# A change to a kernel

A Trainium2 kernel in raw Bass. Each change is traced through the code before it is run; then its result is given, and at the end why.

## The inputs

From the reference program:

~~~python
kernel_name = 'mk_recurrent_d1_jaxref_r4_f577cb'
_drawn_inputs = setup_inputs
def setup_inputs(seed: int=0):
    np.random.seed(seed)
    _w = jnp.asarray
    def _L0_attn_setup():
        import jax, jax.numpy as jnp
        import numpy as np
        NUM_HEADS = 16
        key = jax.random.key(seed)
        ks = jax.random.split(key, 5)
        B, S, H = (2, 512, 256)
        scale = 0.02
        return {'x': jax.random.normal(ks[0], (B, S, H), dtype=jnp.float32), 'w_qkv': jax.random.normal(ks[1], (H, 3 * H), dtype=jnp.float32) * scale, 'b_qkv': jax.random.normal(ks[2], (3 * H,), dtype=jnp.float32) * scale, 'w_out': jax.random.normal(ks[3], (H, H), dtype=jnp.float32) * scale, 'b_out': jax.random.normal(ks[4], (H,), dtype=jnp.float32) * scale}
    _L0_attn_in = _L0_attn_setup()
    def _L0_ffn_setup():
        import jax, jax.numpy as jnp
        import numpy as np
        import math
        D_IN = 256
        FEATURES = (1024, 1024, 256)
        BATCH, SEQ = (8, 512)
        def _conn_dense(kernel_bool, x):
            w = jnp.where(kernel_bool, jnp.float32(1.0), jnp.float32(-1.0))
            return x @ w
        key = jax.random.key(seed)
        kx, kk0, kk1, kk2 = jax.random.split(key, 4)
        x = jax.random.normal(kx, (BATCH, SEQ, D_IN), dtype=jnp.float32)
        k0 = jax.random.randint(kk0, (2 * D_IN, FEATURES[0]), 0, 2).astype(jnp.bool_)
        k1 = jax.random.randint(kk1, (FEATURES[0], FEATURES[1]), 0, 2).astype(jnp.bool_)
        k2 = jax.random.randint(kk2, (FEATURES[1], FEATURES[2]), 0, 2).astype(jnp.bool_)
        s0 = jnp.asarray(1.0 / math.sqrt(2 * D_IN), dtype=jnp.float32)
        s1 = jnp.asarray(1.0 / math.sqrt(FEATURES[0]), dtype=jnp.float32)
        s2 = jnp.asarray(1.0 / math.sqrt(FEATURES[1]), dtype=jnp.float32)
        return {'x': x, 'k0': k0, 'k1': k1, 'k2': k2, 's0': s0, 's1': s1, 's2': s2}
    _L0_ffn_in = _L0_ffn_setup()
    _d = {'L0_attn_x': _L0_attn_in['x'], 'L0_attn_w_qkv': _L0_attn_in['w_qkv'], 'L0_attn_b_qkv': _L0_attn_in['b_qkv'], 'L0_attn_w_out': _L0_attn_in['w_out'], 'L0_attn_b_out': _L0_attn_in['b_out'], 'L0_ffn_k0': _L0_ffn_in['k0'], 'L0_ffn_k1': _L0_ffn_in['k1'], 'L0_ffn_k2': _L0_ffn_in['k2'], 'L0_ffn_s0': _L0_ffn_in['s0'], 'L0_ffn_s1': _L0_ffn_in['s1'], 'L0_ffn_s2': _L0_ffn_in['s2']}
    _x0 = _d['L0_attn_x']
    _d['L0_attn_x'] = jax.random.normal(jax.random.fold_in(jax.random.key(seed), 1), (4, 2048, 256), dtype=_x0.dtype)
    del _x0
    return _d
def setup_inputs(seed=0):
    import zlib
    import numpy as np
    out = dict(_drawn_inputs(seed))
    spreads = {}
    factors = {'L0_attn_w_qkv': 6.412,
     'L0_attn_b_qkv': 6.394,
     'L0_attn_w_out': 4.859,
     'L0_attn_b_out': 5.461}
    for name, (base, spread) in spreads.items():
        noise = np.random.default_rng([zlib.crc32(name.encode()), seed]).standard_normal(out[name].shape)
        drawn = base * np.exp(spread * noise) if base else spread * noise
        out[name] = jnp.asarray(drawn.astype(out[name].dtype))
    for name, factor in factors.items():
        out[name] = (out[name] * factor).astype(out[name].dtype)
    return out
~~~

## The kernel

This version passes the check below. Parts that the changes do not touch are left out, as marked.

~~~python
from contextlib import ExitStack
import numpy as np
import concourse.bass as bass
from concourse import mybir
F32 = mybir.dt.float32
F32R = mybir.dt.float32r
U8 = mybir.dt.uint8
ALU = mybir.AluOpType
ACT = mybir.ActivationFunctionType
AX_X = mybir.AxisListType.X
P = 128
B, S, H = 4, 2048, 256
HEADS, HD = 16, 16
EPS = 1e-5
F0 = 1024
CHUNK = 512
TT = CHUNK // P
NCHUNK = B * S // CHUNK
CPB = S // CHUNK
KH = H // P
KF = F0 // P
GH = 4
NG = HEADS // GH
GROUPS = B * NG
GW = GH * HD
VW = 32
DMA = 16
HI, LO = 0, 1
SPLIT = 2
Q_PARTS = (HI, HI, LO)
K_PARTS = (HI, LO, HI)
PARTS = len(Q_PARTS)
DEPTH = HD * PARTS
DEPTH_MAX = DEPTH + SPLIT
HALF = P // 2
HALVES = 2
PAIRS = GH // HALVES
PIECE = 256
PIECES = B * S // PIECE
PPC = CHUNK // PIECE
FPU = 2
USES = KF // FPU
K_SLOTS = CPB + 2
LOADED_EARLY = (3, 2)
COMPUTING = 4
def k_slot(kc, par):
    return kc if kc < 2 else 2 * kc - 2 + par
class Scratch:
    def __init__(self, nc):
        self.qk = nc.dram_tensor("qk_parts", [2, B, CPB, H, SPLIT, CHUNK], F32, kind="Internal").ap()
        self.v = nc.dram_tensor("v_plain", [NCHUNK, P, TT, H], F32, kind="Internal").ap()
        self.xT = nc.dram_tensor("xn_T", [NCHUNK, P, KH, CHUNK], F32, kind="Internal").ap()
        self.gate = nc.dram_tensor("gate", [NCHUNK, P, TT, H], F32, kind="Internal").ap()
        self.oT = nc.dram_tensor("heads_T", [NCHUNK, H, CHUNK], F32, kind="Internal").ap()
        self.sums = nc.dram_tensor("sums", [NCHUNK, HEADS, CHUNK], F32, kind="Internal").ap()
        self.inv = nc.dram_tensor("inv_sums", [NCHUNK, HEADS, CHUNK], F32, kind="Internal").ap()
class Kept:
    def __init__(self, nc, ctx):
        def sb(name, shape, dt=F32):
            return ctx.enter_context(nc.sbuf_tensor("k_" + name, shape, dt))
# ... lines 61 to 71 left out
        self.q_loaded = [ctx.enter_context(nc.semaphore(f"k_q_loaded{c}")) for c in range(CPB)]
        self.k_loaded = [ctx.enter_context(nc.semaphore(f"k_k_loaded{c}")) for c in range(CPB)]
        self.x_loaded = ctx.enter_context(nc.semaphore("k_x_loaded"))
        self.qk_stored, self.v_stored, self.xT_stored = (
            [ctx.enter_context(nc.semaphore(f"k_{name}{n}")) for n in range(2)] for name in ("qk", "v", "xT"))
        self.through = ctx.enter_context(nc.semaphore("k_through"))
        self.stored = ctx.enter_context(nc.semaphore("k_stored"))
def load_parts(sp, scratch, w, dst, parts, g, c, done):
    b, gg = g // NG, g % NG
    for r, part in enumerate(parts):
        src = scratch.qk[w, b, c, gg * GW:(gg + 1) * GW, part]
        src = src.rearrange("(p j d) n -> j d p n", j=HALVES, d=HD)
        for j in range(HALVES):
            row = j * HALF + r * HD
            sp.dma_start(dst[row:row + HD].bitcast(F32), src[j]).then_inc(done, DMA)
def normalise_and_project(nc, block, x, w_qkv, b_qkv, k0, k1, k2, s0, s1, s2, scratch, kept):
    LN_STEPS = 3
    FIRST_LOADS = 2
    VU = TT // 2
    with ExitStack() as ctx:
        def sb(name, shape, dt=F32):
            return ctx.enter_context(nc.sbuf_tensor("a_" + name, shape, dt))
        def pb(name, shape):
            return ctx.enter_context(nc.psum_tensor("a_" + name, shape, F32))
        def sem(name):
            return ctx.enter_context(nc.semaphore("a_" + name))
# ... lines 98 to 111 left out
        xs = [sb(f"xs{n}", [P, TT, H]) for n in range(2)]
# ... lines 113 to 134 left out
        waited = sem("waited")
# ... lines 136 to 147 left out
        QK_STORES = 2 * KH
        x_t = x.rearrange("b s h -> (b s) h")
        def over_chunks(chunk):
            for i in range(NCHUNK):
                chunk(i, i // 2, i % 2, NCHUNK - 1 - i)
        @block.sync
        def _(sp):
            def load_x(j, par):
                src = x_t[j * CHUNK:(j + 1) * CHUNK, :].rearrange("(t p) h -> p t h", p=P)
                sp.dma_start(xs[par][:], src).then_inc(x_loaded[par], DMA)
            load_x(0, 0)
            sp.dma_start(wqkv[:], w_qkv.rearrange("(k p) f -> p k f", p=P)).then_inc(wqkv_loaded, DMA)
# ... lines 160 to 164 left out
            def store_xT(j, par):
                sp.wait_ge(xT_copied, (j + 1) * KH)
                sp.dma_start(scratch.xT[j], xT[par][:]).then_inc(xT_stored[par], DMA)
# ... lines 168 to 195 left out
        def _(pool):
            pool.memset(kept.identity[:], 0.0).then_inc(consts, 1)
            pool.wait_ge(consts, 1)
            pool.affine_select(out=kept.identity[:], in_=kept.identity[:], pattern=[[-1, P]],
                               compare_op=ALU.not_equal, fill=1.0, base=0, channel_multiplier=1).then_inc(consts, 1)
            pool.memset(minus_one[:], -1.0).then_inc(consts, 1)
            for slot in range(K_SLOTS):
# ... lines 203 to 209 left out
            pool.affine_select(out=kept.mask[:, 0:P], in_=kept.mask[:, 0:P], pattern=[[1, P]], compare_op=ALU.is_ge,
                               fill=-3.0e38, base=0, channel_multiplier=-1).then_inc(blank, 1)
            pool.wait_ge(blank, K_SLOTS + CPB + 3)
            pool.sem_inc(kept.through, 1)
        @block.tensor
        def _(pe):
            def turn(j, par):
                pe.wait_ge(xn_ready, (j + 1) * TT)
                if j > 0:
                    pe.wait_ge(xT_copied, j * KH)
                for ft in range(KH):
                    for t in range(TT):
                        mm = pe.transpose(turned[:, ft, t * P:(t + 1) * P], xs[par][:, t, ft * P:(ft + 1) * P],
                                          kept.identity[:])
                    mm.then_inc(turned_ready, 1)
# ... lines 225 to 251 left out
        def _(act):
# ... lines 253 to 261 left out
            def std_of(j):
                act.wait_ge(var_ready, j + 1)
                act.activation(std[:], var[:], ACT.Sqrt).then_inc(std_ready, 1)
            def copy_high(j, par):
                for ft in range(KH):
                    act.wait_ge(turned_ready, j * KH + ft + 1)
                    act.activation(xT_hi[par][:, ft, :], turned[:, ft, :], ACT.Copy).then_inc(xT_high, 1)
            def copy_whole(j, half, par):
                act.wait_ge(xT_stored[par], (half + 1) * DMA)
                for ft in range(KH):
                    act.wait_ge(xT_low, j * KH + ft + 1)
                    act.activation(xT[par][:, ft, :], turned[:, ft, :], ACT.Copy).then_inc(xT_copied, 1)
            def convert(n):
                if n < KH:
                    act.wait_ge(k0_loaded, DMA)
                    act.activation(kept.w0[:, n, :], k0s[:, 0, n, :], ACT.Copy, scale=2.0).then_inc(w0_first, 1)
                elif n < KH + KF:
                    act.wait_ge(k1_loaded, DMA)
                    act.activation(kept.w1[:, n - KH, :], k1s[:, n - KH, :], ACT.Identity, bias=minus_one[:],
                                   scale=2.0).then_inc(w_ready, 1)
                elif n < KH + KF + 2:
                    act.wait_ge(k2_loaded, DMA)
                    four = slice((n - KH - KF) * 4, (n - KH - KF + 1) * 4)
                    act.activation(kept.w2[:, four, :], k2s[:, four, :], ACT.Identity, bias=minus_one[:],
                                   scale=2.0).then_inc(w_ready, 1)
            def chunk(i, half, par, left):
                act.wait_ge(qk_stored[par], (half + 1) * QK_STORES * DMA)
                for m in range(2 * KH):
                    act.wait_ge(qk_ready, i * 2 * KH + m + 1)
                    act.activation(qk_parts[par][:, m, HI, :], qk_ps[:, m], ACT.Identity,
                                   bias=bqk[:, m:m + 1]).then_inc(qk_high, 1)
                if left > 1:
                    std_of(i + 2)
# ... lines 295 to 318 left out
        def _(dve):
            dve.sem_inc(qk_low, 2 * KH)
            def statistics(j, half, par, tokens):
                if tokens[0] == 0:
                    dve.wait_ge(x_loaded[par], (half + 1) * DMA)
                for t in tokens:
                    dve.bn_stats(stats[:, t, :], xs[par][:, t, :]).then_inc(ln_stat, 1)
            def variance(j):
                dve.wait_ge(ln_stat, (j + 1) * TT)
                dve.sem_inc(waited, 1)
                for t in range(TT):
                    dve.bn_aggr(mean_var[:, t, :], stats[:, t, :]).then_inc(ln_aggr, 1)
                dve.wait_ge(ln_aggr, (j + 1) * TT)
                dve.tensor_scalar(var[:], mean_var[:, :, 1], EPS, None, ALU.add).then_inc(var_ready, 1)
            def deviation(j):
                at = j * LN_STEPS
                dve.wait_ge(std_ready, j + 1)
                dve.reciprocal(inv[:], std[:]).then_inc(ln_step, 1)
                dve.wait_ge(ln_step, at + 1)
                dve.tensor_tensor(newton[:], var[:], inv[:], ALU.mult).then_inc(ln_step, 1)
                dve.wait_ge(ln_step, at + 2)
                dve.tensor_tensor(newton[:], newton[:], std[:], ALU.add).then_inc(ln_step, 1)
                dve.wait_ge(ln_step, at + 3)
                dve.reciprocal(inv[:], newton[:]).then_inc(rstd_ready, 1)
                dve.wait_ge(rstd_ready, 2 * j + 1)
                dve.tensor_scalar(rstd[:], inv[:], 2.0, None, ALU.mult).then_inc(rstd_ready, 1)
            def scaled(j, par, tokens):
                dve.wait_ge(rstd_ready, 2 * j + 2)
                for t in tokens:
                    dve.tensor_scalar(xs[par][:, t, :], xs[par][:, t, :], mean_var[:, t, 0:1], rstd[:, t:t + 1],
                                      ALU.subtract, ALU.mult).then_inc(xn_ready, 1)
            def split_x(j, par):
                for ft in range(KH):
                    dve.wait_ge(xT_high, j * KH + ft + 1)
                    dve.tensor_tensor(xT_lo[par][:, ft, :], turned[:, ft, :], xT_hi[par][:, ft, :].bitcast(F32),
                                      ALU.subtract).then_inc(xT_low, 1)
            def chunk(i, half, par, left):
                def low(m):
                    dve.wait_ge(qk_high, i * 2 * KH + m + 1)
                    dve.scalar_tensor_tensor(qk_parts[par][:, m, LO, :], qk_ps[:, m], bqk[:, m:m + 1],
                                             qk_parts[par][:, m, HI, :].bitcast(F32), ALU.add, ALU.subtract
                                             ).then_inc(qk_low, 1)
# ... lines 361 to 377 left out
                if KH <= i < 2 * KH:
                    k = i - KH
                    dve.wait_ge(w0_first, k + 1)
                    dve.scalar_tensor_tensor(kept.w0[:, k, :], k0s[:, 1, k, :], -2.0, kept.w0[:, k, :].bitcast(F32),
                                             ALU.mult, ALU.add).then_inc(w_ready, 1)
            for j in range(2):
                statistics(j, 0, j, range(TT))
# ... lines 385 to 398 left out
            dve.wait_ge(signs, 3)
            dve.tensor_tensor(kept.gate_scale[:, 0:2], scales[:, 0:2], kept.sign[:], ALU.mult).then_inc(signs, 1)
            dve.wait_ge(signs, 4)
            dve.tensor_tensor(kept.gate_scale[:, 2:3], kept.gate_scale[:, 0:1], kept.gate_scale[:, 1:2],
                              ALU.mult).then_inc(signs, 1)
            dve.wait_ge(signs, 5)
            dve.tensor_scalar(kept.gate_scale[:, 2:3], kept.gate_scale[:, 2:3], scales[:, 2:3], 4.0, ALU.mult,
                              ALU.mult).then_inc(signs, 1)
            dve.wait_ge(signs, 6)
            dve.tensor_scalar(kept.gate_scale[:, 3:4], kept.gate_scale[:, 2:3], -1.0, None, ALU.mult).then_inc(signs, 1)
            over_chunks(chunk)
            dve.wait_ge(qk_low, (NCHUNK + 1) * 2 * KH)
            dve.sem_inc(kept.through, 1)
KB = S // P
P_SLOTS = 4
U_SLOTS = 2
SIG_PARTS = 8
PV_LAG, M_LEAD = 2, 21
LEAD, CATCH_UP = 14, 40
FINISH = 9
BANKS = 7
def main_steps():
    out = []
    for c in reversed(range(CPB)):
        first = TT * c
        order = list(range(KB - 1, first + TT - 1, -1)) + [first + 3, first, first + 2, first + 1]
        for n, kb in enumerate(order):
            cols = min(CHUNK, (kb - first + 1) * P)
            out.append((c, kb, cols, n == 0, n == len(order) - 1))
    return out
def max_units():
    return [(pair, ib, kc, max(ib * P, kc * CHUNK))
            for c in reversed(range(CPB)) for kc in range(CPB - 1, c - 1, -1)
            for ib in range(TT * c, TT * (c + 1)) for pair in range(PAIRS)]
STEPS = len(main_steps())
TOTAL = GROUPS * STEPS
def max_step(j):
    if j < LEAD:
        return j - LEAD
    caught_up = CATCH_UP + M_LEAD
    if j < caught_up:
        return int((j - LEAD) * CATCH_UP / (caught_up - LEAD))
    return j - M_LEAD
def pieces_in_order():
    per = PPC * CPB
    last = [PPC * c + k for c in reversed(range(NCHUNK - CPB, NCHUNK)) for k in range(PPC)]
    return list(range(PIECES - per)) + last
def network_uses():
    out = []
    for k in range(PIECES):
        if k == 0:
            out += [("L0", 0, q, 8) for q in range(USES)]
        out += [("L1", k, q, 32) for q in range(USES)]
        if k + 1 < PIECES:
            out += [("L0", k + 1, q, 8) for q in range(USES)]
        out.append(("L2", k, 0, 32))
    return out
COMBINE = (("fetch", 0), ("fetch_heads", 0), ("bias", 2), ("invert", 3), ("spread", 5), ("scale", 7), ("project", 10))
COMBINE_LATE = (("fetch", 0), ("fetch_heads", 0), ("bias", 1), ("invert", 2), ("spread", 3), ("scale", 4),
                ("project", 6))
COMBINE_LAST = COMBINE_LATE[:-1] + (("project", 5),)
def side_events():
    out = [(-LEAD - 1, 3.7, "split_x", 0), (-LEAD - 1, 3.8, "load_bias"), (-LEAD - 1, 3.9, "stored"),
           (4, 1.5, "spread_bias"), (8, 1.0, "fold_bias")]
    for n in range(GROUPS):
        for at, c, what in ((-32, 3, "load_q"), (-31, 3, "load_k"), (-26, 2, "load_q"), (-25, 2, "load_k"),
                            (-14, 1, "load_q"), (-4, 1, "load_k"), (0, 0, "load_q"), (1, 0, "load_k"),
                            (-12, 3, "load_v"), (-8, 2, "load_v"), (-5, 1, "load_v"), (-1, 0, "load_v"),
                            (-9, 3, "place_v"), (-5, 2, "place_v"), (-1, 1, "place_v"), (3, 0, "place_v")):
            if n == 0 and what != "place_v":
                if c in LOADED_EARLY and what != "load_v":
                    continue
                at = min(at, -LEAD - 1)
            out.append((n * STEPS + at, 3.5, what, n, c))
    chunks = [(n * STEPS + 11, n - NG, COMBINE) for n in range(NG, GROUPS - 1)]
    base = (GROUPS - 1) * STEPS
    chunks += [(base, NCHUNK - CPB - 1, COMBINE), (base + 12, NCHUNK - 1, COMBINE_LATE),
               (base + 20, NCHUNK - 2, COMBINE_LATE), (base + 28, NCHUNK - 3, COMBINE_LATE),
               (base + 35, NCHUNK - 4, COMBINE_LAST)]
    for e, (t, i, stages) in enumerate(chunks):
        for n, (what, gap) in enumerate(stages):
            if what in ("bias", "scale", "project"):
                out += [(t + gap + half, 1.0 + 0.001 * n, what, e, i, half) for half in range(2)]
            else:
                out.append((t + gap, 3.7 + 0.001 * n, what, e, i))
    out += [(base + 34, 3.9, "last_weights"), (TOTAL + PV_LAG, 1.0, "last_sums")]
    return out + [(TOTAL + PV_LAG, 2.0 + half, "last_project", half) for half in range(2)]
class Plan:
    STREAM = 2400.0
    ENTER = {"R": 0.207, "F": 0.207, "V": 0.12}
    SEEN, FREED = 0.28, 0.18
    EXP, MAX, MASKED_MAX = (1430.0, 0.119), (960.0, 0.065), (960.0, 0.2)
    ENOUGH = {"F": 5, "V": 4}
    STRETCH, SLACK = 12, 40
    STAY, SOON = 0.25, 0.6
    WAITING = 3
    AHEAD = 2
    def __init__(self):
        self.steps, self.units, self.uses = main_steps(), max_units(), network_uses()
        self.out, self.banks = [], {}
        self.counts, self.last = {"exp": 0, "ring": 0, "f": 0}, {}
        self.clock = {"PE": 0.0, "ACT": 0.0, "DVE": 0.0, "POOL": 0.0}
        self.release = [0.0] * BANKS
        self.mode = None
# ... lines 503 to 512 left out
    def emit(self, what, *args):
        self.out.append((what, *args))
        return len(self.out) - 1
    def reads(self, engine, ready, rate, columns):
        start = max(self.clock[engine], ready + self.SEEN)
        self.clock[engine] = start + rate[1] + columns / rate[0]
        return self.clock[engine] + self.FREED
    def take(self, key, kind):
        bank = min(range(BANKS), key=lambda n: self.release[n])
        self.clock["PE"] = max(self.clock["PE"], self.release[bank])
        self.release[bank] = float("inf")
        self.counts[kind] += 1
        self.banks[key] = (bank, *self.last.get(bank, (None, 0)))
        self.last[bank] = (kind, self.counts[kind])
        return bank
    def enter(self, mode):
        if self.mode != mode:
            self.clock["PE"] += self.ENTER[mode]
            self.mode = mode
    def end_span(self):
        if self.span:
            self.emit("F", *self.span)
            self.span = None
    def step(self):
        if self.scores == 0:
            return min(0, self.maxima // 4 - LEAD)
        if self.scores < 2 * TOTAL:
            return self.scores // 2
        return max(TOTAL, self.products + PV_LAG)
    def later(self, t, place, what, *args):
        self.side.append((t, place, what, *args))
        self.side.sort(key=lambda e: e[:2])
# ... lines 545 to 576 left out
    def network_behind(self):
        total = sum(use[3] for use in self.uses)
        lead = 28 * 11
        if self.scores == 0:
            return lead * min(1.0, self.maxima / (4 * LEAD)) - self.matmuls
        return lead + (total - lead) * min(1.0, self.scores / 2 / (TOTAL - FINISH)) - self.matmuls
    def network_from(self):
        if self.use == len(self.uses):
            return float("inf")
        if self.done > 0:
            return 0.0
        kind, k, q, _ = self.uses[self.use]
        start = min(self.release)
        if kind != "L0" and q == 0:
            start = max(start, self.split_at[self.needed[kind, k] - 1])
        return start
    def scores_from(self):
        t = self.scores // 2
        if t == TOTAL or t >= self.products + P_SLOTS:
            return float("inf")
        g, s = divmod(t, STEPS)
        return self.rows_at.get((g, self.steps[s][0]), float("inf"))
    def maxima_from(self):
        if self.maxima == GROUPS * len(self.units):
            return float("inf")
        t = self.scores // 2 + self.AHEAD if self.scores else float("inf")
        return 0.0 if max_step(self.maxima // 2) <= t else float("inf")
    def products_from(self):
        t = self.products
        return max(self.probs_at[t], self.copied) if t < self.scores // 2 else float("inf")
# ... lines 607 to 609 left out
        c, kb, cols, _, _ = self.steps[s]
# ... lines 611 to 625 left out
        cols = CHUNK - k0 % CHUNK
# ... lines 627 to 636 left out
    def take_products(self):
        g, s = divmod(self.products, STEPS)
        c, _, cols, _, stop = self.steps[s]
        self.emit("PV", g, s)
        self.clock["PE"] += 4 * cols / self.STREAM
        self.products += 1
        if stop:
            self.emit("out", g, c)
            self.copied = self.reads("ACT", self.clock["PE"], self.EXP, CHUNK)
            self.later(self.step() + 1, 0.0, "keep", g, c)
# ... lines 647 to 691 left out
        rows = min(self.scores_from(), self.maxima_from()) <= now
# ... lines 693 to 766 left out
def attend_and_combine(nc, block, x, b_qkv, w_out, b_out, out, scratch, kept):
    steps, units = main_steps(), max_units()
    SCORES = STEPS * GH
# ... lines 770 to 775 left out
    ROWS = HALVES * SPLIT
    NROWS = HALVES * PAIRS * TT
    with ExitStack() as ctx:
        def sb(name, shape, dt=F32):
            return ctx.enter_context(nc.sbuf_tensor("b_" + name, shape, dt))
        def pb(name, shape):
            return ctx.enter_context(nc.psum_tensor("b_" + name, shape, F32))
        def sem(name):
            return ctx.enter_context(nc.semaphore("b_" + name))
# ... lines 785 to 787 left out
        xs = sb("xs", [P, TT, H])
        heads_T = sb("heads_T", [P, KH, CHUNK])
        inv = sb("inv", [P, KH, CHUNK])
        v_in = sb("v_in", [P, CPB, TT, GW])
        part_max = [sb(f"part_max{n}", [P, NROWS, CPB]) for n in range(2)]
        neg_max = sb("neg_max", [P, P])
        max_parts = sb("max_parts", [NROWS, SPLIT, P], F32R)
        sums_T = sb("sums_T", [P, CHUNK])
        x_hi = sb("x_hi", [P, KH, PIECE], F32R)
        x_lo = sb("x_lo", [P, KH, PIECE], F32R)
        u = sb("u", [P, U_SLOTS, FPU, PIECE])
        u0_hi = sb("u0_hi", [P, KF, PIECE], F32R)
        u0_lo = sb("u0_lo", [P, KF, PIECE], F32R)
        u1_hi = sb("u1_hi", [P, KF, PIECE], F32R)
        u1_lo = sb("u1_lo", [P, KF, PIECE], F32R)
        z = sb("z", [P, FPU, H])
        sig = sb("sig", [P, FPU, H])
        gt = sb("gt", [P, FPU, H])
        wo = sb("wo", [P, KH, H])
        bo = sb("bo", [P, H])
        bv = sb("bv", [P, KH])
        sums = sb("sums", [P, HEADS * CHUNK // P])
        gated_bias = inv[:].rearrange("p k n -> p (k n)").rearrange("p (t h) -> p t h", h=H)
        LAST_HEADS = (NG - 1) * GH
        LAST_ROWS = LAST_HEADS * HD - P
        sum_of, wo_last = xf[:, 0, 0:P], xf[:, 1, 0:H]
        bv_wide = heads_T[:, :, 0:P]
        ps = pb("ps", [P, BANKS, CHUNK])
        pv_ps = pb("pv_ps", [P, CHUNK])
        padded = sem("padded")
        q_loaded, k_loaded, x_loaded = kept.q_loaded, kept.k_loaded, kept.x_loaded
        v_loaded = [sem(f"v_loaded{c}") for c in range(CPB)]
        v_placed = sem("v_placed")
        s_ready = sem("s_ready")
        exp_done = sem("exp_done")
        masked = sem("masked")
        pv_done = sem("pv_done")
        out_done = sem("out_done")
        ring_ready, ring_read = sem("ring_ready"), sem("ring_read")
        neg_done = sem("neg_done")
        max_high = sem("max_high")
        max_rows = sem("max_rows")
        o_stored = [sem(f"o_stored{c}") for c in range(CPB)]
        O_STORES = GH + 1
        weights, bv_spread, bias_added = sem("weights"), sem("bv_spread"), sem("bias_added")
        fetched, sums_fetched, heads_fetched = sem("fetched"), sem("sums_fetched"), sem("heads_fetched")
        FETCHES = 2
        gated, bias_done = sem("gated"), sem("bias_done")
        inverted, inv_stored, inv_spread = sem("inverted"), sem("inv_stored"), sem("inv_spread")
        PER = P // HD
        scaled = sem("scaled")
        y_gated, y_ready, y_stored = sem("y_gated"), sem("y_ready"), sem("y_stored")
        last_blank, last_loaded = sem("last_blank"), sem("last_loaded")
        last_summed, last_inverted, last_scaled = sem("last_summed"), sem("last_inverted"), sem("last_scaled")
        last_projected, last_gated = sem("last_projected"), sem("last_gated")
        x_high, x_split = sem("x_high"), sem("x_split")
        f_ready, f_read = sem("f_ready"), sem("f_read")
        u_high, u_split = sem("u_high"), sem("u_split")
        sig_added, sig_done = sem("sig_added"), sem("sig_done")
        gate_done, gate_stored = sem("gate_done"), sem("gate_stored")
        x_t, out_t = (a.rearrange("b s h -> (b s) h") for a in (x, out))
        def chunk_of(c):
            return CPB - 1 - c
        def gate_of(e, half):
            return gt[:] if e == NCHUNK - 1 and half == 1 else gate[:, half * FPU:(half + 1) * FPU]
        def f_bank(use):
            return ps[:, banks["F", use][0]].rearrange("p (t n) -> p t n", t=FPU)
        @block.sync
        def _(sp):
            def tokens(a, i):
                return a[i * CHUNK:(i + 1) * CHUNK, :].rearrange("(t p) h -> p t h", p=P)
            sp.wait_ge(kept.through, COMPUTING)
            uses = 0
            for what, *arg in order:
                if what == "load_q":
                    g, c = arg
                    if g > 0:
                        sp.wait_ge(s_ready, (g - 1) * SCORES + (last_step[c] + 1) * GH)
                    load_parts(sp, scratch, 0, qst[:, c], Q_PARTS, g, c, q_loaded[c])
# ... lines 867 to 880 left out
                elif what == "negmax":
                    g, c = arg
                    uses += 1
                    sp.wait_ge(ring_read, uses)
                    for j in range(HALVES):
                        for part in range(SPLIT):
# ... lines 887 to 906 left out
                elif what == "fetch":
# ... lines 908 to 912 left out
                    rows = slice(0, len(halves) * FPU)
                    sp.dma_start(gate[:, rows], scratch.gate[i, :, rows, :]).then_inc(fetched, DMA)
                    sp.dma_start(xs[:], tokens(x_t, i)).then_inc(fetched, DMA)
                elif what == "fetch_heads":
                    e, i = arg
                    if e < NCHUNK - 1:
                        sp.wait_ge(o_stored[i % CPB], (i // CPB + 1) * NG * O_STORES * DMA)
                        sp.dma_start(sums[:], scratch.sums[i].rearrange("h (j n) -> (h j) n", j=P // HEADS)
                                     ).then_inc(sums_fetched, DMA)
                        sp.dma_start(heads_T[:], scratch.oT[i].rearrange("(k p) n -> p k n", p=P)
                                     ).then_inc(heads_fetched, DMA)
                    else:
                        sp.wait_ge(o_stored[i % CPB], (GROUPS - 1) * O_STORES * DMA)
                        sp.dma_start(sums[0:LAST_HEADS * P // HEADS],
                                     scratch.sums[i, 0:LAST_HEADS].rearrange("h (j n) -> (h j) n", j=P // HEADS)
                                     ).then_inc(sums_fetched, DMA)
                        sp.dma_start(heads_T[:, 0, :], scratch.oT[i, 0:P]).then_inc(heads_fetched, DMA)
                        sp.dma_start(heads_T[0:LAST_ROWS, 1, :], scratch.oT[i, P:P + LAST_ROWS]).then_inc(heads_fetched, DMA)
                elif what == "invert":
                    e, i = arg
                    n = HEADS if e < NCHUNK - 1 else LAST_HEADS
                    sp.wait_ge(inverted, e + 1)
                    sp.dma_start(scratch.inv[i, 0:n].rearrange("h (j n) -> (h j) n", j=P // HEADS),
                                 sums[0:n * P // HEADS]).then_inc(inv_stored, DMA)
                elif what == "spread":
                    e, i = arg
                    sp.wait_ge(inv_stored, (e + 1) * DMA)
                    sp.wait_ge(bias_done, 2 * (e + 1))
                    src = scratch.inv[i].rearrange("(k h) n -> h k n", k=KH)
                    for h in range(PER):
                        n = KH if e < NCHUNK - 1 or PER + h < LAST_HEADS else 1
                        sp.dma_start(inv[h * HD:(h + 1) * HD, 0:n], src[h, 0:n].partition_broadcast(HD)
                                     ).then_inc(inv_spread, DMA)
                elif what == "last_weights":
                    sp.wait_ge(last_blank, 2)
                    for h in range(GH):
                        row = (LAST_HEADS + h) * HD
                        sp.dma_start(wo_last[h * VW:h * VW + HD], w_out[row:row + HD, :]).then_inc(last_loaded, DMA)
                elif what == "last_project":
                    half, = arg
                    rows = slice(half * FPU, (half + 1) * FPU)
                    sp.wait_ge(y_ready, 2 * NCHUNK + half + 1)
                    sp.dma_start(tokens(out_t, NCHUNK - CPB)[:, rows], xs[:, rows]).then_inc(y_stored, DMA)
                elif what == "project":
                    e, i, half = arg
                    uses += 1
                    if half == 1 and e < NCHUNK - 1:
                        sp.wait_ge(y_ready, 2 * (e + 1))
                        sp.dma_start(tokens(out_t, i), xs[:]).then_inc(y_stored, DMA)
                elif what == "load_x":
                    k, = arg
# ... lines 964 to 966 left out
                    src = scratch.xT[r // PPC, :, :, r % PPC * PIECE:(r % PPC + 1) * PIECE]
                    sp.dma_start(xf[:], src).then_inc(x_loaded, DMA)
                elif what == "gate":
                    k, = arg
                    r = pieces[k]
                    if k + 1 == PIECES:
                        continue
                    sp.wait_ge(gate_done, k + 1)
                    sp.dma_start(scratch.gate[r // PPC, :, r % PPC * FPU:(r % PPC + 1) * FPU, :], gt[:]
                                 ).then_inc(gate_stored, DMA)
# ... lines 977 to 982 left out
                elif what == "load_bias":
                    sp.dma_start(wo[:], w_out.rearrange("(k p) f -> p k f", p=P)).then_inc(weights, DMA)
                    sp.dma_start(bo[:], b_out.partition_broadcast(P)).then_inc(weights, DMA)
                    with nc.allow_non_contiguous_dma(reason="one bias per partition"):
                        sp.dma_start(bv[:], b_qkv[2 * H:3 * H].rearrange("(k p) -> p k", p=P)).then_inc(weights, DMA)
            for c in range(CPB):
                sp.wait_ge(o_stored[c], (GROUPS - (c == 0)) * O_STORES * DMA)
            sp.wait_ge(gate_stored, (PIECES - 1) * DMA)
            sp.wait_ge(inv_stored, NCHUNK * DMA)
            sp.wait_ge(y_stored, (NCHUNK + 1) * DMA)
        @block.gpsimd
        def _(pool):
            pool.wait_ge(kept.through, COMPUTING)
            for what, *arg in order:
                if what == "mask":
# ... lines 998 to 1001 left out
                    pool.affine_select(out=at, in_=at, pattern=[[0, GH], [-1, P]], compare_op=ALU.is_ge,
                                       fill=0.0, base=0, channel_multiplier=1).then_inc(masked, 1)
                elif what == "place_v":
                    g, c = arg
# ... lines 1006 to 1018 left out
                elif what == "F":
                    use, split, need, k, kind, q, lo, hi, end = arg
                    if end and kind == "L2":
                        pool.wait_ge(f_read, use + 1)
                        pool.tensor_scalar(sig[:], sig[:], 1.0, 1.0, ALU.mult, ALU.add).then_inc(sig_added, 1)
                    elif end:
                        u_hi, u_lo = (u0_hi, u0_lo) if kind == "L0" else (u1_hi, u1_lo)
# ... lines 1026 to 1031 left out
                elif what == "gate":
                    k, = arg
                    pool.wait_ge(sig_done, (k + 1) * SIG_PARTS)
                    if k > 0:
                        pool.wait_ge(gate_stored, k * DMA)
                    pool.tensor_tensor(gt[:], z[:], sig[:], ALU.mult).then_inc(gate_done, 1)
                elif what == "spread_bias":
                    pool.wait_ge(weights, 3 * DMA)
                    pool.wait_ge(kept.stored, 1)
                    for k in range(KH):
                        pool.tensor_copy(bv_wide[:, k, :], bv[:, k:k + 1].to_broadcast([P, P])).then_inc(bv_spread, 1)
                elif what == "bias":
                    e, i, half = arg
                    rows = slice(half * FPU, (half + 1) * FPU)
                    pool.wait_ge(fetched, (e + 1) * FETCHES * DMA)
                    pool.wait_ge(bias_added, 1)
                    if e == NCHUNK - 1 and half == 1:
                        pool.wait_ge(gate_done, PIECES)
                    pool.tensor_tensor(gated_bias[:, rows], gate_of(e, half), bo[:].unsqueeze(1).to_broadcast([P, FPU, H]),
                                       ALU.mult).then_inc(gated, 1)
                    pool.wait_ge(gated, 2 * e + half + 1)
                    pool.tensor_tensor(xs[:, rows], xs[:, rows], gated_bias[:, rows], ALU.add).then_inc(bias_done, 1)
                elif what == "scale":
                    e, i, k = arg
                    n = P if e < NCHUNK - 1 or k == 0 else LAST_ROWS
                    pool.wait_ge(heads_fetched, (e + 1 + (e == NCHUNK - 1)) * DMA)
                    pool.wait_ge(inv_spread, (e + 1) * PER * DMA)
                    pool.tensor_tensor(heads_T[0:n, k, :], heads_T[0:n, k, :], inv[0:n, k, :], ALU.mult).then_inc(scaled, 1)
                elif what == "last_weights":
                    pool.memset(xf[:], 0.0).then_inc(last_blank, 1)
                    pool.wait_ge(last_blank, 1)
                    at = sum_of.rearrange("p (h w) -> p h w", w=VW)
                    pool.affine_select(out=at, in_=at, pattern=[[-VW, GH], [0, VW]], compare_op=ALU.not_equal, fill=1.0,
                                       base=-HD, channel_multiplier=1).then_inc(last_blank, 1)
        @block.tensor
        def _(pe):
            pe.wait_ge(kept.through, COMPUTING)
            def claimed(use):
                bank, reader, count = banks[use]
                if reader == "exp":
                    pe.wait_ge(exp_done, count)
                elif reader == "ring":
                    pe.wait_ge(ring_read, count)
                elif reader == "f":
                    pe.wait_ge(f_read, count)
                return ps[:, bank]
            for place, (what, *arg) in enumerate(order):
# ... lines 1079 to 1108 left out
                elif what == "PV":
# ... lines 1110 to 1112 left out
                    if s in diagonal:
                        pe.wait_ge(masked, g * len(diagonal) + diagonal.index(s) + 1)
                    if start and g * CPB + chunk_of(c) > 0:
                        pe.wait_ge(out_done, g * CPB + chunk_of(c))
# ... lines 1117 to 1164 left out
                elif what == "last_sums":
# ... lines 1166 to 1168 left out
                    for half in range(2):
                        cols = slice(half * PIECE, (half + 1) * PIECE)
                        pe.matmul(dst[:, cols], sum_of, sums_T[:, cols], start=True, stop=True).then_inc(last_summed, 1)
                elif what == "last_project":
                    half, = arg
# ... lines 1174 to 1181 left out
        def _(act):
            act.wait_ge(kept.through, COMPUTING)
            for place, (what, *arg) in enumerate(order):
                if what == "S":
                    g, s, pair = arg
                    cols = steps[s][2]
                    for half in range(HALVES):
# ... lines 1189 to 1194 left out
                        act.activation(probs[:, s % P_SLOTS, h, 0:cols], ps[:, banks[place, half][0], 0:cols], ACT.Exp,
                                       scale=HD ** -0.5).then_inc(exp_done, 1)
                elif what == "out":
                    g, c = arg
                    n = g * CPB + chunk_of(c)
                    act.wait_ge(pv_done, g * STEPS + last_step[c] + 1)
                    if n > 0:
                        before, times = (c + 1, g + 1) if c + 1 < CPB else (0, g)
                        act.wait_ge(o_stored[before], times * O_STORES * DMA)
                    act.activation(sums_T[:], pv_ps[:], ACT.Copy).then_inc(out_done, 1)
                elif what == "F":
                    use, split, need, k, kind, q, lo, hi, end = arg
                    if not end:
                        continue
                    if kind == "L2":
                        if k > 0:
                            act.wait_ge(gate_done, k)
                        act.wait_ge(f_ready, use + 1)
                        act.activation(sig[:], f_bank(use), ACT.Exp, scale=kept.gate_scale[:, 3:4])
                        act.activation(z[:], f_bank(use), ACT.Identity, scale=kept.gate_scale[:, 2:3]).then_inc(f_read, 1)
                    else:
                        if split >= U_SLOTS:
# ... lines 1217 to 1219 left out
                        act.activation(u[:, split % U_SLOTS], f_bank(use), ACT.Relu,
                                       scale=kept.sign[:, layer:layer + 1]).then_inc(f_read, 1)
        @block.vector
        def _(dve):
# ... lines 1224 to 1226 left out
            def filled(use):
                nonlocal uses
                uses += 1
                dve.wait_ge(ring_ready, uses)
                return ps[:, banks[use][0]]
            for place, (what, *arg) in enumerate(order):
                if what == "M":
                    g, at = arg
                    pair, ib, kc, k0 = units[at]
                    for j in range(HALVES):
                        row = (j * PAIRS + pair) * TT + ib % TT
                        dst, src = part_max[ib // TT % 2][:, row, kc:kc + 1], filled((place, j))[:, 0:CHUNK - k0 % CHUNK]
                        if kc == ib // TT:
                            dve.tensor_tensor_reduce(src, src, mask[:, 0:CHUNK - k0 % CHUNK], 1.0, -3.0e38, ALU.add,
                                                     ALU.max, dst).then_inc(ring_read, 1)
                        else:
                            dve.tensor_reduce(dst, src, AX_X, ALU.max).then_inc(ring_read, 1)
                elif what == "neg":
                    g, c = arg
                    dve.wait_ge(ring_read, uses)
                    dve.tensor_reduce(neg_max[:, 0:NROWS], part_max[c % 2][:, :, c:CPB], AX_X, ALU.max,
                                      negate=True).then_inc(neg_done, 1)
                elif what == "negmax":
# ... lines 1250 to 1252 left out
                    if at > 0:
                        dve.wait_ge(max_rows, at * ROWS * DMA)
                    dve.tensor_copy(max_parts[:, HI, :], src).then_inc(max_high, 1)
                    dve.wait_ge(max_high, at + 1)
                    dve.tensor_tensor(max_parts[:, LO, :], src, max_parts[:, HI, :].bitcast(F32),
                                      ALU.subtract).then_inc(ring_read, 1)
                elif what == "recip":
                    k, part = arg
# ... lines 1261 to 1263 left out
                    flat = sig[:].rearrange("p t h -> p (t h)")[:, cols]
                    dve.reciprocal(flat, flat).then_inc(sig_done, 1)
                elif what == "fold_bias":
                    dve.wait_ge(weights, 3 * DMA)
                    dve.tensor_tensor(bo[:], filled((place, 0))[:, 0:H], bo[:], ALU.add).then_inc(ring_read, 1)
                    dve.wait_ge(ring_read, uses)
                    dve.sem_inc(bias_added, 1)
                elif what == "invert":
                    e, i = arg
                    rows = slice(0, P if e < NCHUNK - 1 else LAST_HEADS * P // HEADS)
                    dve.wait_ge(sums_fetched, (e + 1) * DMA)
                    dve.reciprocal(sums[rows], sums[rows]).then_inc(inverted, 1)
                elif what == "project":
                    e, i, half = arg
                    rows = slice(half * FPU, (half + 1) * FPU)
                    src = filled((place, 0)).rearrange("p (t h) -> p t h", h=H)
                    dve.wait_ge(bias_done, 2 * (e + 1))
                    dve.wait_ge(scaled, KH * (e + 1))
                    dve.tensor_tensor(gated_bias[:, rows], src, gate_of(e, half), ALU.mult).then_inc(ring_read, 1)
                    dve.wait_ge(ring_read, uses)
                    dve.tensor_tensor(xs[:, rows], xs[:, rows], gated_bias[:, rows], ALU.add).then_inc(y_ready, 1)
                elif what == "last_sums":
                    src = ps[:, banks[place, 0][0]]
                    for half in range(2):
                        cols = slice(half * PIECE, (half + 1) * PIECE)
                        dve.wait_ge(last_summed, 2)
                        dve.reciprocal(heads_T[:, 0, cols], src[:, cols]).then_inc(last_inverted, 1)
                        dve.wait_ge(last_inverted, half + 1)
                        dve.tensor_tensor(sums_T[:, cols], sums_T[:, cols], heads_T[:, 0, cols], ALU.mult
                                          ).then_inc(last_scaled, 1)
                elif what == "last_project":
                    half, = arg
                    rows = slice(half * FPU, (half + 1) * FPU)
                    src = ps[:, banks[place, 0][0]].rearrange("p (t h) -> p t h", h=H)
                    dve.wait_ge(last_projected, half + 1)
                    dve.tensor_tensor(gated_bias[:, rows], src, gate_of(NCHUNK - 1, half), ALU.mult).then_inc(last_gated, 1)
                    dve.wait_ge(last_gated, half + 1)
                    dve.wait_ge(y_ready, 2 * NCHUNK)
                    dve.tensor_tensor(xs[:, rows], xs[:, rows], gated_bias[:, rows], ALU.add).then_inc(y_ready, 1)
def build(nc, a, out):
    scratch = Scratch(nc)
    with ExitStack() as ctx:
        kept = Kept(nc, ctx)
        block = ctx.enter_context(nc.Block())
        normalise_and_project(nc, block, a["L0_attn_x"], a["L0_attn_w_qkv"], a["L0_attn_b_qkv"], a["L0_ffn_k0"],
                              a["L0_ffn_k1"], a["L0_ffn_k2"], a["L0_ffn_s0"], a["L0_ffn_s1"], a["L0_ffn_s2"],
                              scratch, kept)
        attend_and_combine(nc, block, a["L0_attn_x"], a["L0_attn_b_qkv"], a["L0_attn_w_out"], a["L0_attn_b_out"], out, scratch, kept)
INPUTS = ("L0_attn_x", "L0_attn_w_qkv", "L0_attn_b_qkv", "L0_attn_w_out", "L0_attn_b_out",
          "L0_ffn_k0", "L0_ffn_k1", "L0_ffn_k2", "L0_ffn_s0", "L0_ffn_s1", "L0_ffn_s2")
def kernel(**inputs):
    from concourse import bacc
    from concourse.bass_utils import run_bass_kernel_spmd
    nc = bacc.Bacc("TRN2", target_bir_lowering=False, num_devices=1)
    nc.disable_value_cache = True
    arrays, args = {}, {}
    for name in INPUTS:
# ... lines 1321 to 1323 left out
        args[name] = nc.dram_tensor(name, array.shape, mybir.dt.from_np(array.dtype), kind="ExternalInput").ap()
    out = nc.dram_tensor("out", [B, S, H], F32, kind="ExternalOutput").ap()
# ... lines 1326 to 1329 left out
~~~

## The check

Each version is built for the chip and then run in the instruction-level simulator with its race detector on. The run must end, and the outputs must be finite and agree with the reference within bounds. A version can fail by a data race, a semaphore race, a deadlock, NaN or inf, wrong values, a read of memory that it has not written, or a refusal by the build. The simulator fills memory that was never written with NaN and refuses most reads of bytes that still belong to an earlier tile.

## Change 1, to the kernel above

~~~diff
--- before.py
+++ after.py
@@ -454,9 +454,9 @@
         out.append(("L2", k, 0, 32))
     return out
 COMBINE = (("fetch", 0), ("fetch_heads", 0), ("bias", 2), ("invert", 3), ("spread", 5), ("scale", 7), ("project", 10))
-COMBINE_LATE = (("fetch", 0), ("fetch_heads", 0), ("bias", 1), ("invert", 2), ("spread", 3), ("scale", 4),
-                ("project", 6))
-COMBINE_LAST = COMBINE_LATE[:-1] + (("project", 5),)
+COMBINE_LATE = (("fetch", 0), ("fetch_heads", 0), ("bias", 2), ("invert", 2), ("spread", 4), ("scale", 6),
+                ("project", 8))
+COMBINE_LAST = (("fetch", 0), ("fetch_heads", 0), ("invert", 1), ("spread", 2), ("bias", 2), ("scale", 4))
 def side_events():
     out = [(-LEAD - 1, 3.7, "split_x", 0), (-LEAD - 1, 3.8, "load_bias"), (-LEAD - 1, 3.9, "stored"),
            (4, 1.5, "spread_bias"), (8, 1.0, "fold_bias")]
@@ -472,9 +472,9 @@
             out.append((n * STEPS + at, 3.5, what, n, c))
     chunks = [(n * STEPS + 11, n - NG, COMBINE) for n in range(NG, GROUPS - 1)]
     base = (GROUPS - 1) * STEPS
-    chunks += [(base, NCHUNK - CPB - 1, COMBINE), (base + 12, NCHUNK - 1, COMBINE_LATE),
-               (base + 20, NCHUNK - 2, COMBINE_LATE), (base + 28, NCHUNK - 3, COMBINE_LATE),
-               (base + 35, NCHUNK - 4, COMBINE_LAST)]
+    chunks += [(base - 14, NCHUNK - CPB - 1, COMBINE), (base + 7, NCHUNK - 1, COMBINE_LATE),
+               (base + 17, NCHUNK - 2, COMBINE_LATE), (base + 28, NCHUNK - 3, COMBINE_LATE),
+               (base + 37, NCHUNK - 4, COMBINE_LAST)]
     for e, (t, i, stages) in enumerate(chunks):
         for n, (what, gap) in enumerate(stages):
             if what in ("bias", "scale", "project"):
@@ -482,6 +482,7 @@
             else:
                 out.append((t + gap, 3.7 + 0.001 * n, what, e, i))
     out += [(base + 34, 3.9, "last_weights"), (TOTAL + PV_LAG, 1.0, "last_sums")]
+    out += [(TOTAL + PV_LAG, 1.5 + 0.1 * half, "project", len(chunks) - 1, chunks[-1][1], half) for half in range(2)]
     return out + [(TOTAL + PV_LAG, 2.0 + half, "last_project", half) for half in range(2)]
 class Plan:
     STREAM = 2400.0
@@ -808,6 +809,7 @@
         bv = sb("bv", [P, KH])
         sums = sb("sums", [P, HEADS * CHUNK // P])
         gated_bias = inv[:].rearrange("p k n -> p (k n)").rearrange("p (t h) -> p t h", h=H)
+        last_gated_bias = v_in[:].rearrange("p c t w -> p (c t w)").rearrange("p (t h) -> p t h", h=H)
         LAST_HEADS = (NG - 1) * GH
         LAST_ROWS = LAST_HEADS * HD - P
         sum_of, wo_last = xf[:, 0, 0:P], xf[:, 1, 0:H]
@@ -848,6 +850,8 @@
         x_t, out_t = (a.rearrange("b s h -> (b s) h") for a in (x, out))
         def chunk_of(c):
             return CPB - 1 - c
+        def gated_of(e):
+            return gated_bias if e < NCHUNK - 1 else last_gated_bias
         def gate_of(e, half):
             return gt[:] if e == NCHUNK - 1 and half == 1 else gate[:, half * FPU:(half + 1) * FPU]
         def f_bank(use):
@@ -937,7 +941,8 @@
                 elif what == "spread":
                     e, i = arg
                     sp.wait_ge(inv_stored, (e + 1) * DMA)
-                    sp.wait_ge(bias_done, 2 * (e + 1))
+                    if e < NCHUNK - 1:
+                        sp.wait_ge(bias_done, 2 * (e + 1))
                     src = scratch.inv[i].rearrange("(k h) n -> h k n", k=KH)
                     for h in range(PER):
                         n = KH if e < NCHUNK - 1 or PER + h < LAST_HEADS else 1
@@ -1047,10 +1052,10 @@
                     pool.wait_ge(bias_added, 1)
                     if e == NCHUNK - 1 and half == 1:
                         pool.wait_ge(gate_done, PIECES)
-                    pool.tensor_tensor(gated_bias[:, rows], gate_of(e, half), bo[:].unsqueeze(1).to_broadcast([P, FPU, H]),
+                    pool.tensor_tensor(gated_of(e)[:, rows], gate_of(e, half), bo[:].unsqueeze(1).to_broadcast([P, FPU, H]),
                                        ALU.mult).then_inc(gated, 1)
                     pool.wait_ge(gated, 2 * e + half + 1)
-                    pool.tensor_tensor(xs[:, rows], xs[:, rows], gated_bias[:, rows], ALU.add).then_inc(bias_done, 1)
+                    pool.tensor_tensor(xs[:, rows], xs[:, rows], gated_of(e)[:, rows], ALU.add).then_inc(bias_done, 1)
                 elif what == "scale":
                     e, i, k = arg
                     n = P if e < NCHUNK - 1 or k == 0 else LAST_ROWS
@@ -1279,9 +1284,9 @@
                     src = filled((place, 0)).rearrange("p (t h) -> p t h", h=H)
                     dve.wait_ge(bias_done, 2 * (e + 1))
                     dve.wait_ge(scaled, KH * (e + 1))
-                    dve.tensor_tensor(gated_bias[:, rows], src, gate_of(e, half), ALU.mult).then_inc(ring_read, 1)
+                    dve.tensor_tensor(gated_of(e)[:, rows], src, gate_of(e, half), ALU.mult).then_inc(ring_read, 1)
                     dve.wait_ge(ring_read, uses)
-                    dve.tensor_tensor(xs[:, rows], xs[:, rows], gated_bias[:, rows], ALU.add).then_inc(y_ready, 1)
+                    dve.tensor_tensor(xs[:, rows], xs[:, rows], gated_of(e)[:, rows], ALU.add).then_inc(y_ready, 1)
                 elif what == "last_sums":
                     src = ps[:, banks[place, 0][0]]
                     for half in range(2):
@@ -1296,10 +1301,10 @@
                     rows = slice(half * FPU, (half + 1) * FPU)
                     src = ps[:, banks[place, 0][0]].rearrange("p (t h) -> p t h", h=H)
                     dve.wait_ge(last_projected, half + 1)
-                    dve.tensor_tensor(gated_bias[:, rows], src, gate_of(NCHUNK - 1, half), ALU.mult).then_inc(last_gated, 1)
+                    dve.tensor_tensor(last_gated_bias[:, rows], src, gate_of(NCHUNK - 1, half), ALU.mult).then_inc(last_gated, 1)
                     dve.wait_ge(last_gated, half + 1)
                     dve.wait_ge(y_ready, 2 * NCHUNK)
-                    dve.tensor_tensor(xs[:, rows], xs[:, rows], gated_bias[:, rows], ALU.add).then_inc(y_ready, 1)
+                    dve.tensor_tensor(xs[:, rows], xs[:, rows], last_gated_bias[:, rows], ALU.add).then_inc(y_ready, 1)
 def build(nc, a, out):
     scratch = Scratch(nc)
     with ExitStack() as ctx:
~~~

### Trace

1. Hunks in order.
   - Stage tables: `COMBINE_LATE` gaps move. `COMBINE_LAST` becomes fetch 0, fetch_heads 0, invert 1, spread 2, bias 2, scale 4, with no "project".
   - `chunks`: start steps become base-14, +7, +17, +28, +37.
   - `side_events`: two "project" events for the last chunk are added at (TOTAL+PV_LAG, 1.5) and (…, 1.6).
   - `last_gated_bias`: a new view over `v_in`.
   - `gated_of(e)`: picks `gated_bias` (bytes of `inv`) or the `v_in` view.
   - SP "spread": the `bias_done` wait is dropped for e = 15.
   - Pool "bias", DVE "project" and DVE "last_project": they go through the new view.

2. Numbers. `main_steps` gives 4+8+12+16 = 40 steps per group. GROUPS = 16, so base = 600, TOTAL = 640 and TOTAL+PV_LAG = 642. The list holds n = 4..14 as e = 0..10, then e = 11..15 starting at 586, 607, 617, 628, 637.

3. Does any chunk's fetch overtake the previous chunk's project?
   - e=10 projects at 581, 582; e=11 fetches at 586.
   - e=11 projects at 596, 597; e=12 fetches at 607.
   - e=12 projects at 615, 616; e=13 fetches at (617, 3.7).
   - e=13 projects at 625, 626; e=14 fetches at 628.
   - e=14 projects at 636 and (637, 1.006); e=15 fetches at (637, 3.7).

   All are in order. SP's `sp.wait_ge(y_ready, 2 * (e + 1))` therefore stands before each next load of `xs`.

4. Can the e=12 fetch deadlock? It takes chunk 15 (c=3), whose last step is 603. Its fetch_heads is at (607, 3.701) and waits on `o_stored[3]`. The store follows "keep", placed by `self.later(self.step() + 1, 0.0, "keep", g, c)`. If the product of step 603 is taken at step 605 or 606, keep lies at 606 or 607 with place 0.0, ahead of the fetch. Only the full `P_SLOTS` lag of 4 puts keep at 608. `choose` and the scheduling lines are left out, so this remains a possibility and not a finding.

5. Shape of the view: `v_in` is [P, 4, 4, 64], 1024 fp32 per partition. TT*H = 4*256 = 1024, so the rearranges fit, and the new operands are ordinary SBUF fp32. Nothing new is allocated.

6. Who else touches `v_in` late? The last load_v is at base-1 = 599 and the last place_v, in the Pool program, at base+3 = 603. The first write through the view is Pool "bias" at (639, 1.004). The body of place_v is left out. By the printed events, every load and placement stands before the bias in the list, and Pool's own waits on `gated` for e=12 to 14 (`pool.wait_ge(gated, 2 * e + half + 1)`) lie between the placements and it. The first reader of the view waits on `gated`, 2*15+0+1 = 31, so the bytes are written under the new name before the read.

7. Does "spread" for e=15 still wait for earlier users of `inv`? SP reaches it at (639, 3.703). At (637, 1.006) SP waited for `y_ready` >= 30. DVE raises that count with the adds that read `gated_bias` for e=14, after waiting on `scaled` for 2*15 = 30. Both the e=14 gated reads and the e=14 scaling reads of `inv` are finished. The e=15 bias no longer uses those bytes, so the dropped wait is covered.

8. Pool "bias", half 1, at (640, 1.004) waits `gate_done` >= PIECES, which Pool itself raises. This wait used to sit at step 637 and is now later in Pool's order. The move cannot put it ahead of a gate that it formerly followed.

9. Now the moved "project" of e=15. With the old tables it lay at 635+5 = 640 and 641, place 1.006, ahead of last_sums at (642, 1.0). Now the events sort as last_sums (642, 1.0), scale of k=1 (642, 1.005), project (642, 1.5), project (642, 1.6), last_project (642, 2.0) and (642, 3.0). The key is `self.side.sort(key=lambda e: e[:2])`. Scale of k=0 is at (641, 1.005). Does last_sums touch anything that project still needs?

10. DVE "last_sums" does `dve.wait_ge(last_summed, 2)` and then `dve.reciprocal(heads_T[:, 0, cols], src[:, cols])`. It uses `heads_T[:, 0, :]` as scratch, all 512 columns over two halves. The e=15 project multiplies the scaled heads of the first 128 rows, which Pool leaves in `heads_T[0:n, k, :]` with k = 0. The PE lines of "project" are left out, but DVE's project waits for `scaled` and takes a PE result, and `wo` is the matching weight, so `heads_T` is the operand.

11. What could order these? PE increments `last_summed` on the two `sum_of` by `sums_T` matmuls. In the new order those are issued before the project matmuls, so `last_summed` = 2 says nothing about project's reads. DVE's waits on `bias_done` and `scaled`, and its wait for the ring bank, belong to its own "project" block, now after last_sums in DVE's program. The old order had them before the overwrite, which closed the hazard. The write of `heads_T[:, 0, :]` and the PE read are now unordered.

12. The same write also meets Pool's scale of k=0, which reads and writes `heads_T[0:128, 0, :]` and increments `scaled`. DVE's printed last_sums waits for no `scaled` count. A wait in the hidden PE prelude of last_sums (lines 1166 to 1168) could order this second pair. It could not order the first, since PE's project reads are issued after the increments that release DVE.

13. Could values survive? They could if DVE ran after the project matmuls, but its last_sums block does not wait for them. Reciprocals of sums can replace the first 128 head rows, so wrong output is a second consequence.

14. The remaining place is `last_gated_bias` in last_project half 0, which overwrites rows 0:2 read by project's half-0 add. Both are on DVE, whose queue the Trainium skill's TensorE page calls strict FIFO, and project half 1's wait on `ring_read` stands between them. The update of `xs` waits `y_ready` >= 32. This pair is ordered.

15. Weighing. The `v_in` view and the dropped wait hold, and the keep margin at 607 is only a possibility. The certain fault is that last_sums now precedes the final project on PE and DVE while its scratch is still project's operand. With the race detector on, the forecast is a data race on `heads_T[:, 0, :]`, reported ahead of the wrong values it would also cause.

Verdict before the run: it fails with a data race (chance of passing: 6 in 100).

### Result

The version failed with a data race.

~~~text
RaceCondition: Single-core race (core 0)
WRITE(b_heads_T) without proper synchronization with prior op WRITE(b_heads_T) that updates b_heads_fetched to 256, but this WRITE only waited on b_heads_fetched >= 240. The prior op is SDMA packets on HWDGE queue of SP (qSPDynamicHW) engines 0,1,2,3,4,5,6,7,8,9,10,11,12,13,14,15 (#1802 on engine 0).
Prior Instruction I-4634 :  SP DMACopy out=[dt.float32@b_heads_T_set:[[1024, 128], [1, 512]]] in=[dt.float32@heads_T_set+1572864:[[512, 128], [1, 512]]] queue=qSPDynamicHW mode=Copy oob_is_err=True cce_op=AluOpType.bypass single_packet=False ant_dge_precooked=True  update:S[b_heads_fetched]+=16
Current Instruction I-42144 : DVE Reciprocal wait:S[b_last_summed]>=2 out=[dt.float32@b_heads_T_set:[[1024, 128], [1, 256]]] in=[dt.float32@b_ps_set+2560:[[3584, 128], [1, 256]]]  update:S[b_last_inverted]++1
~~~

## Trying a fix

Steps 9 to 12 found it: `last_sums` runs before the last `project`. I-42144 overwrites `heads_T` having only `b_heads_fetched` >= 240, chunk entry 14's count. I-4634, entry 15's first heads load, raises it to 256. `last_sums` must follow `project`, whose DVE waits cover load, scale and matmul.

~~~diff
--- before.py
+++ after.py
@@ -482,5 +482,5 @@
             else:
                 out.append((t + gap, 3.7 + 0.001 * n, what, e, i))
-    out += [(base + 34, 3.9, "last_weights"), (TOTAL + PV_LAG, 1.0, "last_sums")]
+    out += [(base + 34, 3.9, "last_weights"), (TOTAL + PV_LAG, 1.7, "last_sums")]
     out += [(TOTAL + PV_LAG, 1.5 + 0.1 * half, "project", len(chunks) - 1, chunks[-1][1], half) for half in range(2)]
     return out + [(TOTAL + PV_LAG, 2.0 + half, "last_project", half) for half in range(2)]
~~~

At place 1.7, `last_sums` follows both projects at 1.5 and 1.6 and precedes `last_project` at 2.0. DVE has then waited for `scaled` >= 32 and for each project's `ring_ready`, so the loads, scales and matmul reads of `heads_T` lie behind the reciprocal. The late projects, new tables and `v_in` view stay. Risks are the left-out planner's treatment of the place and a hidden use of `v_in`; both look modest. Chance of passing: 80 in 100.

The patched version passed the check.

The run confirms that the new order clears the race and that the left-out planner accepts place 1.7, which the forecast rested on; it was not run on a chip. The patch cures the fault. It gives up the overlap of the last sums with the final projections, while the late project, the new gaps and the `v_in` view stay. Another place is the DVE block of "last_sums", with reciprocal scratch outside `heads_T`.

## Why change 1 failed

A DMA's data may be taken as landed by an engine whose waits reach that DMA's completion count, directly or through another engine, if no other DMA in flight on the same semaphore can fill that count (entry 15's two head loads share `heads_fetched`, so Pool waits for the total); the code's waits show it and the Trainium skill's DMA page agrees. Here DVE's knowledge reached only 240 of `b_heads_fetched`, not 256. Before the change, project's wait for `scaled` = 32 implied Pool's wait for (15+1+1)*16 = 272.

A chip would be exposed too: DVE's printed waits let the reciprocal overwrite head rows that the later projection needs (likely wrong values, not run).

The trace in hindsight. Steps 9 to 12 decided it. The trace named the PE read and Pool's scale as partners; the message names the fetch DMA instead, another access left open by the same missing wait. Step 10 rested on left-out PE lines for the operand of project. Step 12's doubt about a hidden PE wait is settled: DVE's knowledge stopped short of that fetch, so PE passed on nothing newer about it. Step 4's deadlock doubt is settled by the patched version, which keeps the same fetch steps and passed. Step 13's wrong values remain not run.

To carry over. When a stage is moved later in a shared event list, list the waits each engine met in it, and check every block that now runs earlier for scratch writes into that stage's operands, including against the DMA that fills them.
